# A change to a kernel

A Trainium2 kernel in Tile for eight cores. Each change is traced through the code before it is run; then its result is given, and at the end why.

## The inputs

From the reference program:

~~~python
kernel_name = 'mk_seq_postln_d1_jaxref_r4_859797'
~~~

The reference program's inputs, by name, type and shape, before any split over the cores:

~~~text
L0_attn_x: bfloat16 [2, 1024, 512]
L0_attn_Wq: bfloat16 [512, 512]
L0_attn_bq: bfloat16 [512]
L0_attn_Wk: bfloat16 [128, 512]
L0_attn_bk: bfloat16 [128]
L0_attn_Wv: bfloat16 [128, 512]
L0_attn_bv: bfloat16 [128]
L0_attn_Wo: bfloat16 [512, 512]
L0_attn_bo: bfloat16 [512]
L0_ffn_gate_w: bfloat16 [1408, 512]
L0_ffn_up_w: bfloat16 [1408, 512]
L0_ffn_down_w: bfloat16 [512, 1408]
L0_ffn_gate_s: bfloat16 [1408]
L0_ffn_up_s: bfloat16 [1408]
L0_ffn_down_s: bfloat16 [512]
~~~

## The kernel

This version passes the check below. Parts that the changes do not touch are left out, as marked.

~~~python
from collections import deque
import numpy as np
import concourse.bass as bass
import concourse.tile as tile
from concourse import mybir
from concourse.libnrt import PhysicalAddress, get_dma_mask_from_physical, logical_to_physical_core_id
F32 = mybir.dt.float32
BF = mybir.dt.bfloat16
FH = mybir.dt.float16
U32 = mybir.dt.uint32
I32 = mybir.dt.int32
AF = mybir.ActivationFunctionType
OP = mybir.AluOpType
AX = mybir.AxisListType
P = 128
D = 512
# ... lines 17 to 19 left out
QW = 0.4
def input_shard_spec():
    return {"L0_attn_x": ("core_a", None, None)}
def _tables():
    inv = 1.0 / 10000.0 ** (np.arange(0, 16, 2, dtype=np.float32) / np.float32(16))
    ang = np.arange(SEQ, dtype=np.float32)[:, None] * inv[None, :].astype(np.float32)
    c = np.concatenate([np.cos(ang), np.cos(ang)], -1)
    s = np.concatenate([-np.sin(ang), np.sin(ang)], -1)
    cs = np.stack([c, s], 1).astype(np.float32)
    return np.ascontiguousarray(cs.reshape(8, P, 32).transpose(1, 0, 2))
def kernel(tc, ins, outs):
    nc = tc.nc
    x = ins["L0_attn_x"]
    out = outs[0]
    rope_d = nc.inline_tensor(_tables(), name="rope_tab")
    id_d = nc.inline_tensor(np.eye(P, dtype=np.float16), name="ident_tab")
    from contextlib import ExitStack
    with ExitStack() as es, nc.allow_low_precision(reason="bf16 and fp16 operands"), nc.allow_non_contiguous_dma(reason="broadcast rows"):
        con = es.enter_context(tc.sbuf_pool(name="con", bufs=1))
# ... lines 39 to 46 stand in the diff
        wvT = con.tile([P, 4, 128], BF, name="wvT")
        wqT = [con.tile([P, 4, 256], BF, name=f"wqT{h}") for h in range(2)]
        woT = con.tile([P, 4, D], BF, name="woT")
        gT = con.tile([P, 4, INTER], BF, name="gT")
        uT = con.tile([P, 4, INTER], BF, name="uT")
        dT = con.tile([P, NI, D], BF, name="dT")
        xT0 = [con.tile([P, 4, 256], BF, name=f"xT0{j}") for j in range(2)]
        xT1 = con.tile([P, 4, 512], BF, name="xT1")
        xoT = [con.tile([P, 4, P], BF, name=f"xoT{t}") for t in range(2)]
        xown = [con.tile([P, D], BF, name=f"xown{t}") for t in range(2)]
        xob = [con.tile([P, D], BF, name=f"xob{t}") for t in range(2)]
        csq = con.tile([P, 2, 2, 16], F32, name="csq")
        cs = con.tile([P, 8, 2, 16], F32, name="cs")
        idh = con.tile([P, P], FH, name="idh")
        idb = con.tile([P, P], BF, name="idb")
        brow = con.tile([P, 768], BF, name="brow")
        bo_b = con.tile([P, D], BF, name="bo_b")
# ... lines 64 to 68 left out
        qB = con.tile([P, 256], F32, name="qB")
        ds_b = con.tile([P, D], BF, name="ds_b")
        dsh = con.tile([P, D], BF, name="dsh")
        Kn = [con.tile([P, 4, 2, 4, 32], FH, name=f"Kn{u}") for u in range(2)]
        Vn = [con.tile([P, 4, 8, 32], BF, name=f"Vn{u}") for u in range(2)]
        Qn = [con.tile([P, 2, 4, 4, 32], FH, name=f"Qn{t}") for t in range(2)]
        Qt = [con.tile([P, 2, 4, 32], FH, name=f"Qt{t}") for t in range(2)]
        KT = [con.tile([P, 2, 256], FH, name=f"KT{u}") for u in range(4)]
        QT = [[con.tile([P, 4, P], FH, name=f"QT{t}{g}") for g in range(2)] for t in range(2)]
        SUM = con.tile([P, 2, 2, 16], F32, name="SUM")
        onat = [con.tile([P, D], BF, name=f"onat{t}") for t in range(2)]
        n2 = [con.tile([P, 32], F32, name=f"n2_{t}") for t in range(2)]
        top = [con.tile([P, 1], F32, name=f"top_{t}") for t in range(2)]
        oh = [con.tile([P, 32], F32, name=f"oh_{t}") for t in range(2)]
        noh = [con.tile([P, 32], F32, name=f"noh_{t}") for t in range(2)]
        otop = [con.tile([P, D], BF, name=f"otop{t}") for t in range(2)]
        gath = [con.tile([P, 7, D], BF, name=f"gath{t}") for t in range(2)]
        x1c = [con.tile([P, D], BF, name=f"x1c{t}") for t in range(2)]
        z20 = con.tile([P, D], F32, name="z20")
        oT1 = con.tile([P, 4, P], BF, name="oT1")
# ... lines 89 to 91 left out
        flag = con.tile([1, 1], I32, name="flag")
        res = [con.tile([P, D], BF, name=f"res{t}") for t in range(2)]
        ms = es.enter_context(tc.manual_schedule())
# ... lines 95 to 100 left out
        nc.scalar.dma_start(csq[:].rearrange("p t c d -> p (t c d)"), rope_d[:, bass.ds(blk * 2, 2), :].rearrange("p t f -> p (t f)"))
# ... lines 102 to 108 left out
        nc.gpsimd.dma_start(brow[0:1, 0:512], ins["L0_attn_bq"][:].unsqueeze(0))
        nc.gpsimd.dma_start(brow[0:1, 512:640], ins["L0_attn_bk"][:].unsqueeze(0))
        nc.gpsimd.dma_start(brow[0:1, 640:768], ins["L0_attn_bv"][:].unsqueeze(0))
        nc.sync.dma_start_transpose(gT[:], ins["L0_ffn_gate_w"][:, :])
        nc.sync.dma_start(gs_b[:], ins["L0_ffn_gate_s"][:].unsqueeze(0).to_broadcast([P, INTER]))
        nc.sync.dma_start_transpose(uT[:], ins["L0_ffn_up_w"][:, :])
        nc.sync.dma_start(us_b[:], ins["L0_ffn_up_s"][:].unsqueeze(0).to_broadcast([P, INTER]))
        nc.sync.dma_start_transpose(dT[:], ins["L0_ffn_down_w"][:, :])
        nc.sync.dma_start(ds_b[:], ins["L0_ffn_down_s"][:].unsqueeze(0).to_broadcast([P, D]))
        nc.sync.dma_start(bo_b[:], ins["L0_attn_bo"][:].unsqueeze(0).to_broadcast([P, D]))
        nc.sync.dma_start_transpose(woT[:], ins["L0_attn_Wo"][:, :])
        nc.vector.memset(warm[:], 1.0)
        nc.vector.memset(ones[:], 0.0)
        nc.vector.memset(ones[0:1, :], 1.0)
        nc.vector.memset(zero[:], 0.0)
        nc.vector.memset(Kn[0][:], 0.0)
        nc.vector.memset(Kn[0][:, :, :, :, 16:17], 1.0)
        nc.vector.memset(Kn[0][:, :, :, :, 17:18], 64.0)
        nc.vector.memset(Qn[0][:], 0.0)
        nc.gpsimd.memset(Vn[0][:], 1.0)
        nc.gpsimd.memset(mhalf[:], -0.5)
# ... lines 130 to 135 stand in the diff
            for d in rhs.shape[1:]:
                n *= d
            cols[0] += n
            nc.tensor.matmul(out, lhsT=lhsT, rhs=rhs, start=start, stop=stop, **kw)
        def tr(out, in_, ident):
            cols[0] += P
            nc.tensor.transpose(out, in_, ident)
        def kv_mm(u, ps, h, tiles=(0, 1, 2, 3)):
            w = wkT if h == 0 else wvT
            for n, i in enumerate(tiles):
                xs = xT1[:, :, i * P : (i + 1) * P] if u else xT0[i // 2][:, :, (i % 2) * P : (i % 2 + 1) * P]
                for kt in range(4):
                    mm(ps[:, n, :], xs[:, kt, :], w[:, kt, :], kt == 0, False)
                mm(ps[:, n, :], ones[:], brow[:, 512 + h * 128 : 640 + h * 128], False, True)
        def v_copy(u, ps, eng):
            eng(Vn[u][:, :, :, 0:16], ps[:].rearrange("p t (h d) -> p t h d", d=16))
        def k_rope(u, ps, i0=0, n=4, between=None):
            kin = ps.rearrange("p t (h d) -> p t h d", d=16)
# ... lines 154 to 166 stand in the diff
                    tr(pt[:, gg, i, :], Kn[u][:, i0 + i, gg].rearrange("p j d -> p (j d)"), idh[:])
        def k_copy(u, pt, eng):
            eng(KT[u][:].rearrange("p g (t k) -> p g t k", k=P), pt)
# ... lines 170 to 176 stand in the diff
            mm(ps, ones[:], brow[:, gg * 256 : (gg + 1) * 256], False, True)
        def q_rope(t, gg, src):
# ... lines 179 to 208 stand in the diff
                nc.tensor.matmul(
                    s[:, i, :],
                    lhsT=KT[c // 2][32 * j : 32 * j + 32, gg, (c % 2) * P : (c % 2 + 1) * P],
# ... lines 212 to 229 stand in the diff
                nc.tensor.matmul(
                    o[32 * j : 32 * j + 32, :],
                    lhsT=Vn[c // 4][:, c % 4, gg * 4 + j, :],
# ... lines 233 to 409 stand in the diff
                nc.scalar.activation(y[:], lv[:], AF.Exp, scale=-0.5)
                return mv, y, nm
            y = wk.tile([P, 1], F32, name="rs_y")
            v = wk.tile([P, 1], F32, name="rs_v")
            nc.gpsimd.tensor_scalar(v[:], mv[:, 1:2], 1e-5, None, OP.add)
# ... lines 415 to 449 stand in the diff
                pg = ps_m.tile([P, 4, P], F32, tag="m", name="psg")
                pu = ps_m.tile([P, 4, P], F32, tag="m", name="psu")
                for (pw, w) in ((pg, gT), (pu, uT)):
                    for i in range(n):
                        for kt in range(4):
                            mm(pw[:, i, :], w[:, kt, (i0 + i) * P : (i0 + i + 1) * P], x1T[:, kt, :], (kt == 0), (kt == 3))
                            if kt % 2 == 1:
                                yield 0
# ... lines 458 to 464 stand in the diff
                mm(pf[:], hT[:, i, :], dT[:, i, :], False, (i == NI - 1))
                yield 0
            nc.scalar.copy(z2, pf[:])
            yield 0
        def safe_rows(t):
            sm = SUM[:, t].rearrange("p g h -> p (g h)")
            ge = wk.tile([P, 32], F32, name="okge")
            nc.gpsimd.tensor_scalar(ge[:], sm, 1e-30, None, OP.is_ge)
            if t == 0:
                nc.gpsimd.tensor_tensor(ge[:], ge[:], noh[0][:], OP.mult)
            le = wk.tile([P, 32], F32, name="okle")
            nc.gpsimd.tensor_scalar(le[:], sm, 1e34, None, OP.is_le)
            nc.gpsimd.tensor_tensor(okb[:, t, :], ge[:], le[:], OP.mult)
        def gen_safe0():
            safe_rows(0)
            yield 0
        def gen_ot1():
# ... lines 482 to 488 stand in the diff
                nc.gpsimd.tensor_tensor(xob[t][:], xown[t][:], bo_b[:], OP.add)
            for kt in range(4):
                nc.gpsimd.tensor_tensor(gT[:, kt, :], gT[:, kt, :], gs_b[:], OP.mult)
            for kt in range(4):
                nc.gpsimd.tensor_tensor(uT[:, kt, :], uT[:, kt, :], us_b[:], OP.mult)
            nc.gpsimd.tensor_scalar(dsh[:], ds_b[:], 0.5, None, OP.mult)
            for i in range(NI):
                nc.gpsimd.tensor_tensor(dT[:, i, :], dT[:, i, :], dsh[:], OP.mult)
            for t in range(2):
                nc.gpsimd.memset(gath[t][:], 0.0)
        nc.vector.tensor_copy(idb[:], idh[:])
        wt = ps_s.tile([P, 2, 512], F32, tag="sa", name="pswarm")
        def dummy(n):
# ... lines 502 to 508 stand in the diff
        dummy(6)
        ptx = ps_m.tile([P, 4, P], BF, tag="m", name="psx0")
        x_tr(0, ptx[:])
        dummy(2)
        psqa = ps_o.tile([P, 512], F32, tag="o", name="psqa")
        psqb = ps_s.tile([P, 2, 512], F32, tag="sb", name="psqb")
        q_mm(0, 0, psqa[:, 0:256])
        w_tr(wkT, wkn)
        q_mm(0, 1, psqb[:, 0, 0:256])
        q_rope(0, 0, psqa[:, 0:256])
        sq0 = wk.tile([P, 2, 4, 4, 16], F32, name="sq0")
        nc.scalar.copy(qB[:], psqb[:, 0, 0:256])
        for gg, src in ((1, qB[:]), (0, psqa[:, 0:256])):
            nc.scalar.activation(sq0[:, gg].rearrange("p r j d -> p j r d"), src.rearrange("p (j r d) -> p j r d", r=4, d=16), AF.Square)
        nc.scalar.dma_start(xown[1][:], xr[bass.ds(blk * 2 + 1, 1), :, :].rearrange("a p d -> p (a d)"))
        def n2_half(gg):
            nc.vector.tensor_reduce(n2[0][:, gg * 16 : gg * 16 + 16], sq0[:, gg].rearrange("p r j d -> p (r j) d"), AX.X, OP.add)
        n2_half(1)
        nc.gpsimd.memset(Kn[1][:], 0.0)
        nc.gpsimd.memset(Kn[1][:, :, :, :, 16:17], 1.0)
        nc.gpsimd.memset(Kn[1][:, :, :, :, 17:18], 64.0)
        nc.gpsimd.memset(Vn[1][:], 1.0)
        nc.gpsimd.memset(Qt[0][:], 0.0)
        nc.gpsimd.memset(Qn[1][:], 0.0)
        nc.gpsimd.memset(Qt[1][:], 0.0)
        dummy(2)
        pka = ps_m.tile([P, 2, 128], F32, tag="m", name="psk0a")
        kv_mm(0, pka, 0, (0, 1))
        k_rope(0, pka[:], 0, 2, lambda: n2_half(0))
        pkb = ps_m.tile([P, 2, 128], F32, tag="m", name="psk0b")
# ... lines 539 to 545 stand in the diff
        ptq = ps_o.tile([P, 4, P], FH, tag="o", name="psqt0")
        q_tr(0, 0, ptq)
        q_copy(0, 0, ptq[:], nc.vector.tensor_copy)
        pv0 = ps_m.tile([P, 4, 128], F32, tag="m", name="psv0")
        kv_mm(0, pv0[:, 0:2], 1, (0, 1))
# ... lines 551 to 612 stand in the diff
            c0 = cols[0]
# ... lines 614 to 621 stand in the diff
            zh = z1[h][:, 0, 0:256]
            mm(zh, idb[:], xob[1][:, h * 256 : (h + 1) * 256], True, False)
            for kt in range(2):
                mm(zh, oT1[:, kt, :], woT[:, kt, h * 256 : (h + 1) * 256], False, False)
        pt = ps_o.tile([P, 4, 4, 32], BF, tag="o", name="psob")
        for r in range(4):
            tr(pt[:, r].rearrange("p j d -> p (j d)"), obt[:, r * P : (r + 1) * P], idb[:])
        rec = wk.tile([P, 4, 4], F32, name="recf")
        nc.vector.reciprocal(rec[:], pt[:, :, :, 16])
        nc.vector.tensor_tensor(
            onat[1][:, 256:512].rearrange("p (j r d) -> p r j d", r=4, d=16), pt[:, :, :, 0:16],
            rec[:].unsqueeze(3).to_broadcast([P, 4, 4, 16]), OP.mult)
        nc.vector.tensor_copy(SUM[:, 1, 1, :].rearrange("p (r j) -> p r j", r=4), pt[:, :, :, 16])
        safe_rows(1)
        fill(1800)
        pt = ps_o.tile([P, 2, P], BF, tag="o", name="psot1")
        for kt in range(2):
            tr(pt[:, kt, :], onat[1][:, (kt + 2) * P : (kt + 3) * P], idb[:])
        nc.scalar.copy(oT1[:, 2:4, :], pt[:])
        nc.scalar.preload_act_table_set("natural_log_exp_and_others")
        fill(600)
        for h in range(2):
            for kt in (2, 3):
                mm(z1[h][:, 0, 0:256], oT1[:, kt, :], woT[:, kt, h * 256 : (h + 1) * 256], False, kt == 3)
        def ln_halves(dst, zs, mv, y, nm):
            nmy = wk.tile([P, 1], F32, name="nmy")
            nc.scalar.activation(nmy[:], nm[:], AF.Identity, scale=y[:])
            nc.scalar.activation(dst[:, 256:512], zs[1], AF.Identity, bias=nmy[:], scale=y[:])
            ln_apply(dst[:, 0:256], zs[0], mv, y)
        zs = [z1[h][:, 0, 0:256] for h in range(2)]
        stats = ln_stats(zs, "act")
        pc = ps_o.tile([1, 64], F32, tag="o", name="pscnt")
        nc.tensor.matmul(pc[:], lhsT=warm[:, 0:1], rhs=okb[:].rearrange("p t h -> p (t h)"), start=True, stop=True)
        nc.vector.tensor_reduce(flag[:], pc[:], AX.X, OP.add)
        ln_halves(x1c[1], zs, *stats)
        nc.scalar.preload_act_table_set("silu_and_others")
        fill(3000)
        x1T = wk.tile([P, 4, P], BF, name="x1T")
        trans4(x1T[:], x1c[1])
# ... lines 661 to 667 stand in the diff
        def proj(pw, w, i0, n):
            for i in range(n):
                for kt in range(4):
                    mm(pw[:, i, :], w[:, kt, (i0 + i) * P : (i0 + i + 1) * P], x1T[:, kt, :], (kt == 0), (kt == 3))
        sgs = []
        for (i0, n), pg in zip(chunks, pgs):
            proj(pg, gT, i0, n)
            sg = wk.tile([P, 4, P], F32, name="sg", bufs=3)
            nc.scalar.activation(sg[:, 0:n], pg[:, 0:n], AF.Silu)
            sgs.append(sg)
            if i0 == 0:
                lnorm(res[0][:], z20[:])
        nc.scalar.preload_act_table_set("natural_log_exp_and_others")
        for (i0, n), pu, sg in zip(chunks, pus, sgs):
            proj(pu, uT, i0, n)
            nc.vector.scalar_tensor_tensor(hT[:, i0 : i0 + n, :], sg[:, 0:n], 2.0, pu[:, 0:n], OP.mult, OP.mult)
        pf = [ps_m.tile([P, 256], F32, tag="m", name="psf") for h in range(2)]
        for h in range(2):
            mm(pf[h][:], idb[:], x1c[1][:, h * 256 : (h + 1) * 256], True, False)
            for i in range(8):
                mm(pf[h][:], hT[:, i, :], dT[:, i, h * 256 : (h + 1) * 256], False, False)
        for h in range(2):
            for i in range(8, NI):
                mm(pf[h][:], hT[:, i, :], dT[:, i, h * 256 : (h + 1) * 256], False, i == NI - 1)
# ... lines 692 to 694 left out
        with tc.If(good < P * 63):
            for t in range(2):
                nc.vector.memset(qheads(t)[:, :, 16:18], 0.0)
                mxs = wk.tile([P, 32, 2], F32, name="mxs")
                for rnd in range(2):
                    for gg in range(2):
                        pt = ps_m.tile([P, 4, P], FH, tag="m", name="psqf")
                        q_tr(t, gg, pt)
                        q_copy(t, gg, pt[:], nc.vector.tensor_copy)
                    if rnd == 1:
                        break
                    for gg in range(2):
                        for r in range(4):
                            for j in range(4):
                                for h in range(2):
                                    ps = ps_m.tile([P, 512], F32, tag="m", name="psmx")
                                    for i in range(2):
                                        nc.tensor.matmul(
                                            ps[:, i * 256 : (i + 1) * 256],
                                            lhsT=QT[t][gg][32 * j : 32 * j + 32, r, :],
                                            rhs=KT[2 * h + i][32 * j : 32 * j + 32, gg, :],
                                            start=True, stop=True,
                                        )
                                    k = gg * 16 + r * 4 + j
                                    nc.vector.tensor_reduce(mxs[:, k, h : h + 1], ps[:], AX.X, OP.max)
                    mneg = wk.tile([P, 32], F32, name="mneg")
                    nc.vector.tensor_tensor(mneg[:], mxs[:, :, 0], mxs[:, :, 1], OP.max)
                    nc.vector.tensor_scalar(mneg[:], mneg[:], -1.0, None, OP.mult)
                    nc.vector.tensor_scalar(qheads(t)[:, :, 17:18], mneg[:].unsqueeze(2), 1.0 / 64, None, OP.mult)
                    nc.vector.scalar_tensor_tensor(qheads(t)[:, :, 16:17], qheads(t)[:, :, 17:18], -64.0, mneg[:].unsqueeze(2), OP.mult, OP.add)
# ... lines 725 to 733 stand in the diff
                        pass
                for g in (gen_ln1(t), gen_ffn(t, z20[:])):
                    for _ in g:
                        pass
                rs = wk.tile([P, D], BF, name="rs")
                lnorm(rs[:], z20[:], "dve")
                nc.gpsimd.tensor_copy(res[t][:], rs[:])
        ov = out.rearrange("b (c t p) d -> p (b c) t d", t=2, p=P)
        def send(cc, t):
            for arm in tc.SwitchCoreId([mybir.EngineType.Pool]):
                node = arm.node_id_4
# ... lines 745 to 761 left out
~~~

## The check

Each version is built for the chip and then run in the instruction-level simulator with its race detector on. The run must end, and the outputs must be finite and agree with the reference within bounds. A version can fail by a data race, a semaphore race, a deadlock, NaN or inf, wrong values, a read of memory that it has not written, or a refusal by the build. The simulator fills memory that was never written with NaN and refuses most reads of bytes that still belong to an earlier tile. Tile gives a tile its slot at its first write; tiles of one tag take their slots in the order in which the code first writes them, while other ready work may be reordered; a deadlock over slots is found when the kernel is built.

## Change 1, to the kernel above

~~~diff
--- before.py
+++ after.py
@@ -39,8 +39,8 @@
         wk = es.enter_context(tc.sbuf_pool(name="wk", bufs=2))
         pp = es.enter_context(tc.sbuf_pool(name="pp", bufs=8))
         ps_s = es.enter_context(tc.psum_pool(name="ps_s", bufs=1))
-        ps_o = es.enter_context(tc.psum_pool(name="ps_o", bufs=1))
-        ps_m = es.enter_context(tc.psum_pool(name="ps_m", bufs=3))
+        ps_o = es.enter_context(tc.psum_pool(name="ps_o", bufs=2))
+        ps_m = es.enter_context(tc.psum_pool(name="ps_m", bufs=2))
         wkT = con.tile([P, 4, 128], BF, name="wkT")
         wkn = con.tile([P, D], BF, name="wkn")
         wvn = con.tile([P, D], BF, name="wvn")
@@ -130,6 +130,23 @@
         nc.gpsimd.memset(eps[:], 1e-5)
         junk = wk.tile([P, 1], BF, name="junk")
         nc.scalar.activation(junk[:], warm[:, 0:1], AF.Exp)
+        now = [0.0]
+        dve_end = [0.0]
+        class Dve:
+            def __getattr__(self, name):
+                op = getattr(nc.vector, name)
+                def call(*a, **k):
+                    src = a[1] if len(a) > 1 and hasattr(a[1], "dtype") else a[0]
+                    n = 1
+                    for d in src.shape[1:]:
+                        n *= d
+                    wide = src.dtype in (F32, U32, I32)
+                    dve_end[0] = max(dve_end[0], now[0] + 500) + n * (1.05 if wide else 0.55) + 130 + (64 if n > 64 else 0)
+                    return op(*a, **k)
+                return call
+        dve = Dve()
+        def after_dve(more=0):
+            return dve_end[0] + 250 + more
         cols = [0]
         def mm(out, lhsT, rhs, start, stop, **kw):
             n = 1
@@ -154,13 +171,13 @@
             ct = cs[:, 4 * u + i0 : 4 * u + i0 + n]
             t1 = wk.tile([P, 4, 8, 16], FH, name="t1")[:, 0:n]
             t2 = wk.tile([P, 4, 8, 16], FH, name="t2")[:, 0:n]
-            nc.vector.tensor_tensor(t2[:, :, :, 0:8], kin[:, :, :, 8:16], ct[:, :, 1, 0:8].unsqueeze(2).to_broadcast([P, n, 8, 8]), OP.mult)
-            nc.vector.tensor_tensor(t2[:, :, :, 8:16], kin[:, :, :, 0:8], ct[:, :, 1, 8:16].unsqueeze(2).to_broadcast([P, n, 8, 8]), OP.mult)
-            nc.vector.tensor_tensor(t1, kin, ct[:, :, 0].unsqueeze(2).to_broadcast([P, n, 8, 16]), OP.mult)
+            dve.tensor_tensor(t2[:, :, :, 0:8], kin[:, :, :, 8:16], ct[:, :, 1, 0:8].unsqueeze(2).to_broadcast([P, n, 8, 8]), OP.mult)
+            dve.tensor_tensor(t2[:, :, :, 8:16], kin[:, :, :, 0:8], ct[:, :, 1, 8:16].unsqueeze(2).to_broadcast([P, n, 8, 8]), OP.mult)
+            dve.tensor_tensor(t1, kin, ct[:, :, 0].unsqueeze(2).to_broadcast([P, n, 8, 16]), OP.mult)
             if between:
                 between()
             kout = Kn[u][:, i0 : i0 + n].rearrange("p t g j d -> p t (g j) d")[:, :, :, 0:16]
-            nc.vector.tensor_tensor(kout, t1, t2, OP.add)
+            dve.tensor_tensor(kout, t1, t2, OP.add)
         def k_tr(u, i0, pt):
             for i in range(2):
                 for gg in range(2):
@@ -170,7 +187,7 @@
         def x_tr(t, pt):
             for kt in range(4):
                 tr(pt[:, kt, :], xown[t][:, kt * P : (kt + 1) * P], idb[:])
-            nc.vector.tensor_copy(xoT[t][:], pt)
+            dve.tensor_copy(xoT[t][:], pt)
         def q_mm(t, gg, ps):
             for kt in range(4):
                 mm(ps, xoT[t][:, kt, :], wqT[gg][:, kt, :], (kt == 0), False)
@@ -179,30 +196,34 @@
             qin = src.rearrange("p (h d) -> p h d", d=16)
             t1 = wk.tile([P, 16, 16], FH, name="tq1")
             t2 = wk.tile([P, 16, 16], FH, name="tq2")
-            nc.vector.tensor_tensor(t2[:, :, 0:8], qin[:, :, 8:16], csq[:, t, 1, 0:8].unsqueeze(1).to_broadcast([P, 16, 8]), OP.mult)
-            nc.vector.tensor_tensor(t2[:, :, 8:16], qin[:, :, 0:8], csq[:, t, 1, 8:16].unsqueeze(1).to_broadcast([P, 16, 8]), OP.mult)
-            nc.vector.tensor_tensor(t1[:], qin, csq[:, t, 0].unsqueeze(1).to_broadcast([P, 16, 16]), OP.mult)
+            dve.tensor_tensor(t2[:, :, 0:8], qin[:, :, 8:16], csq[:, t, 1, 0:8].unsqueeze(1).to_broadcast([P, 16, 8]), OP.mult)
+            dve.tensor_tensor(t2[:, :, 8:16], qin[:, :, 0:8], csq[:, t, 1, 8:16].unsqueeze(1).to_broadcast([P, 16, 8]), OP.mult)
+            dve.tensor_tensor(t1[:], qin, csq[:, t, 0].unsqueeze(1).to_broadcast([P, 16, 16]), OP.mult)
             a = t1[:].rearrange("p (j r) d -> p j r d", r=4)
             b = t2[:].rearrange("p (j r) d -> p j r d", r=4)
             o = Qn[t][:, gg].rearrange("p r j d -> p j r d")[:, :, :, 0:16]
-            nc.vector.tensor_tensor(o, a, b, OP.add)
+            dve.tensor_tensor(o, a, b, OP.add)
         def qheads(t):
             return Qn[t][:].rearrange("p g r j d -> p (g r j) d")
         def q_norm(t, sq):
-            nc.vector.tensor_reduce(n2[t][:], sq[:], AX.X, OP.add)
-            nc.vector.tensor_reduce(top[t][:], n2[t][:], AX.X, OP.max)
+            dve.tensor_reduce(n2[t][:], sq[:], AX.X, OP.add)
+            dve.tensor_reduce(top[t][:], n2[t][:], AX.X, OP.max)
         def q_shift(t):
-            nc.vector.tensor_reduce(top[t][:], n2[t][:], AX.X, OP.max)
+            dve.tensor_reduce(top[t][:], n2[t][:], AX.X, OP.max)
             ohm = wk.tile([P, 32], F32, name="ohm")
-            nc.vector.tensor_scalar(ohm[:], n2[t][:], top[t][:], -30000.0, OP.is_ge, OP.mult)
-            nc.vector.scalar_tensor_tensor(qheads(t)[:, :, 16:17], n2[t][:].unsqueeze(2), -QW, ohm[:].unsqueeze(2), OP.mult, OP.add)
+            dve.tensor_scalar(ohm[:], n2[t][:], top[t][:], -30000.0, OP.is_ge, OP.mult)
+            dve.scalar_tensor_tensor(qheads(t)[:, :, 16:17], n2[t][:].unsqueeze(2), -QW, ohm[:].unsqueeze(2), OP.mult, OP.add)
         def q_tr(t, gg, pt):
             for r in range(4):
                 tr(pt[:, r, :], Qn[t][:, gg, r].rearrange("p j d -> p (j d)"), idh[:])
         def q_copy(t, gg, pt, eng):
             eng(QT[t][gg][:], pt)
+        steps = [(0, 0, c) for c in range(4)] + [(0, 1, c) for c in range(8)] + [(0, 0, c) for c in range(4, 8)]
+        steps += [(1, gg, c) for gg in range(2) for c in range(8)]
+        def unit(m):
+            return steps[m][0] * 2 + steps[m][1]
         def scores(m, h):
-            t, gg, c = m // 16, (m // 8) % 2, m % 8
+            t, gg, c = steps[m]
             s = ps_s.tile([P, 2, 512], F32, tag="sa" if h == 0 else "sb", name="pss")
             for i in range(2):
                 j = 2 * h + i
@@ -212,18 +233,20 @@
                     rhs=QT[t][gg][32 * j : 32 * j + 32].rearrange("p r q -> p (r q)"),
                     start=True, stop=True,
                 )
+            now[0] += 904
             e = pp.tile([P, 2, 512], BF, tag="e", name="e")
             nc.scalar.activation(e[:], s[:], AF.Exp, scale=0.25)
             return e
+        qdone, locked = [0], [False]
         otile = {}
         obs = {}
         ready = [False, False]
         def get_o(m):
-            if m // 8 not in otile:
-                otile[m // 8] = ps_o.tile([P, 512], F32, tag="o", name="pso")
-            return otile[m // 8]
+            if unit(m) not in otile:
+                otile[unit(m)] = ps_o.tile([P, 512], F32, tag="o", name="pso")
+            return otile[unit(m)]
         def pv(m, ea, eb):
-            gg, c = (m // 8) % 2, m % 8
+            t, gg, c = steps[m]
             o = get_o(m)
             for j in range(4):
                 e = ea if j < 2 else eb
@@ -233,177 +256,183 @@
                     rhs=e[:, j % 2, :],
                     start=(c == 0), stop=(c == 7), tile_position=(0, 32 * j), skip_group_check=True,
                 )
-        def gen_kv():
+        def gen_kvq():
+            pt = ps_m.tile([P, 4, P], BF, tag="m", name="psx1")
+            x_tr(1, pt[:])
+            yield 0
             pk1 = ps_m.tile([P, 4, 128], F32, tag="m", name="psk1")
             kv_mm(1, pk1[:, 0:2], 0, (0, 1))
             yield 0
             kv_mm(1, pk1[:, 2:4], 0, (2, 3))
             k_rope(1, pk1[:])
-            yield 0
+            kdone = after_dve()
+            yield 0
+            ps = ps_m.tile([P, D], F32, tag="m", name="psq")
+            q_mm(1, 0, ps[:, 0:256])
+            q_rope(1, 0, ps[:, 0:256])
+            yield 0
+            q_mm(1, 1, ps[:, 256:512])
+            yield min(kdone, 10500)
+            pt = ps_m.tile([P, 2, 2, 2, P], FH, tag="m", name="pskt1")
+            for i in range(2):
+                k_tr(1, 2 * i, pt[:, i])
+                k_copy(2 + i, pt[:, i], dve.tensor_copy)
+            kdone = after_dve()
+            q_rope(1, 1, ps[:, 256:512])
+            yield min(kdone, 14000)
             pv1 = ps_m.tile([P, 4, 128], F32, tag="m", name="psv1")
             kv_mm(1, pv1[:, 0:2], 1, (0, 1))
             yield 0
             kv_mm(1, pv1[:, 2:4], 1, (2, 3))
-            yield 0
-            for i in range(2):
-                pt = ps_m.tile([P, 2, 2, P], FH, tag="m", name="pskt1")
-                k_tr(1, 2 * i, pt)
-                k_copy(2 + i, pt[:], nc.vector.tensor_copy)
-            v_copy(1, pv1, nc.vector.tensor_copy)
-            q_rope(0, 1, qB[:])
+            v_copy(1, pv1, dve.tensor_copy)
             yield 0
         def gen_k0b():
             kv_mm(0, pv0[:, 2:4], 1, (2, 3))
-            v_copy(0, pv0, nc.vector.tensor_copy)
+            v_copy(0, pv0, dve.tensor_copy)
             yield 0
             ptb = ps_m.tile([P, 2, 2, P], FH, tag="m", name="pskt0b")
             k_tr(0, 2, ptb)
-            k_copy(1, ptb[:], nc.vector.tensor_copy)
+            k_copy(1, ptb[:], dve.tensor_copy)
+            q_rope(0, 1, qB[:])
+            qdone[0] = after_dve()
             yield 0
         def gen_q0b():
+            yield min(qdone[0], 5000)
             pt = ps_m.tile([P, 4, P], FH, tag="m", name="psqt")
             q_tr(0, 1, pt)
-            q_copy(0, 1, pt[:], nc.vector.tensor_copy)
+            q_copy(0, 1, pt[:], dve.tensor_copy)
             yield 0
         def gen_topscore(t, out):
-            nc.vector.tensor_scalar(oh[t][:], n2[t][:], top[t][:], None, OP.is_ge)
+            dve.tensor_scalar(oh[t][:], n2[t][:], top[t][:], None, OP.is_ge)
             q = qheads(t)[:, :, 0:16]
             qm = wk.tile([P, 2, 4, 4, 16], FH, name="qm")
-            nc.vector.tensor_tensor(qm[:].rearrange("p g r j d -> p (g r j) d"), q, oh[t][:].unsqueeze(2).to_broadcast([P, 32, 16]), OP.mult)
-            yield -2
+            dve.tensor_tensor(qm[:].rearrange("p g r j d -> p (g r j) d"), q, oh[t][:].unsqueeze(2).to_broadcast([P, 32, 16]), OP.mult)
+            yield 0
             for gg in range(2):
-                nc.vector.tensor_reduce(Qt[t][:, gg, :, 0:16], qm[:, gg].rearrange("p r j d -> p j d r"), AX.X, OP.add)
-            yield -4
+                dve.tensor_reduce(Qt[t][:, gg, :, 0:16], qm[:, gg].rearrange("p r j d -> p j d r"), AX.X, OP.add)
+            yield after_dve()
             pt = ps_m.tile([P, 2, P], FH, tag="m", name="pstop")
             for gg in range(2):
                 tr(pt[:, gg, :], Qt[t][:, gg].rearrange("p j d -> p (j d)"), idh[:])
             qtt = wk.tile([P, 2, P], FH, name="qtt")
-            nc.vector.tensor_copy(qtt[:], pt[:])
-            yield 2
+            dve.tensor_copy(qtt[:], pt[:])
+            yield after_dve()
             mx = wk.tile([P, 2], F32, name="mx")
+            locked[0] = t == 0
             for h in range(2):
                 ps = ps_m.tile([P, 512], F32, tag="m", name=f"pstops{h}")
                 out.append(ps)
                 for i in range(2):
                     for gg in range(2):
                         mm(ps[:, i * 256 : (i + 1) * 256], qtt[:, gg, :], KT[2 * h + i][:, gg, :], (gg == 0), (gg == 1))
-                nc.vector.tensor_reduce(mx[:, h : h + 1], ps[:], AX.X, OP.max)
+                dve.tensor_reduce(mx[:, h : h + 1], ps[:], AX.X, OP.max)
                 yield 0
             out.append(mx)
         def gen_q1():
-            pt = ps_m.tile([P, 4, P], BF, tag="m", name="psx1")
-            x_tr(1, pt[:])
-            yield 2
-            ps = ps_m.tile([P, D], F32, tag="m", name="psq")
-            for gg in range(2):
-                q_mm(1, gg, ps[:, gg * 256 : (gg + 1) * 256])
-                yield 0
-            for gg in range(2):
-                q_rope(1, gg, ps[:, gg * 256 : (gg + 1) * 256])
-                yield -2
             q = qheads(1)[:, :, 0:16]
             sq = wk.tile([P, 32, 16], BF, name="sq1")
-            nc.vector.tensor_tensor(sq[:], q, q, OP.mult)
+            dve.tensor_tensor(sq[:], q, q, OP.mult)
             q_norm(1, sq)
-            yield -2
+            yield 0
             out = []
             yield from gen_topscore(1, out)
             mx = out[2]
             mt = wk.tile([P, 1], F32, name="mt")
-            nc.vector.tensor_tensor(mt[:], mx[:, 0:1], mx[:, 1:2], OP.max)
+            dve.tensor_tensor(mt[:], mx[:, 0:1], mx[:, 1:2], OP.max)
             a = wk.tile([P, 32], F32, name="sa")
-            nc.vector.tensor_scalar(a[:], n2[1][:], QW, None, OP.mult)
+            dve.tensor_scalar(a[:], n2[1][:], QW, None, OP.mult)
             b = wk.tile([P, 32], F32, name="sb")
-            nc.vector.scalar_tensor_tensor(b[:], a[:], mt[:], oh[1][:], OP.subtract, OP.mult)
-            nc.vector.tensor_tensor(qheads(1)[:, :, 16:17], b[:].unsqueeze(2), a[:].unsqueeze(2), OP.subtract)
-            yield -3
+            dve.scalar_tensor_tensor(b[:], a[:], mt[:], oh[1][:], OP.subtract, OP.mult)
+            dve.tensor_tensor(qheads(1)[:, :, 16:17], b[:].unsqueeze(2), a[:].unsqueeze(2), OP.subtract)
+            yield after_dve()
             for gg in range(2):
                 pt = ps_m.tile([P, 4, P], FH, tag="m", name="psqt")
                 q_tr(1, gg, pt)
-                q_copy(1, gg, pt[:], nc.vector.tensor_copy)
+                q_copy(1, gg, pt[:], dve.tensor_copy)
                 yield 0
             ready[1] = True
         def gen_top0():
             t = 0
-            nc.vector.tensor_scalar(noh[t][:], n2[t][:], top[t][:], None, OP.is_lt)
+            dve.tensor_scalar(noh[t][:], n2[t][:], top[t][:], None, OP.is_lt)
             out = []
             yield from gen_topscore(t, out)
             mx = out[2]
             nm = wk.tile([P, 1], F32, name="nm")
-            nc.vector.tensor_scalar(nm[:], mx[:, 0:1], mx[:, 1:2], -0.25, OP.max, OP.mult)
-            yield -2
+            dve.tensor_scalar(nm[:], mx[:, 0:1], mx[:, 1:2], -0.25, OP.max, OP.mult)
+            yield 0
             et = wk.tile([P, 2, 512], BF, name="et")
             for h in range(2):
                 nc.scalar.activation(et[:, h, :], out[h][:], AF.Exp, bias=nm[:], scale=0.25)
-            yield -3
+            locked[0] = False
+            yield max(after_dve(), now[0]) + 2000
             pt = ps_m.tile([P, 8, P], BF, tag="m", name="pset")
             for c in range(8):
                 tr(pt[:, c, :], et[:, c // 4, (c % 4) * P : (c % 4 + 1) * P], idb[:])
             eT = wk.tile([P, 8, P], BF, name="eT")
-            nc.vector.tensor_copy(eT[:], pt[:])
-            yield 2
+            dve.tensor_copy(eT[:], pt[:])
+            yield after_dve()
             po = ps_m.tile([P, 8, 17], F32, tag="m", name="psot")
             for c in range(8):
                 mm(po[:], eT[:, c, :], Vn[c // 4][:, c % 4, :, 0:17], (c == 0), (c == 7))
                 if c == 3:
                     yield 0
             rt = wk.tile([P, 8], F32, name="rt")
-            nc.vector.reciprocal(rt[:], po[:, :, 16])
+            dve.reciprocal(rt[:], po[:, :, 16])
             ot = wk.tile([P, 8, 16], BF, name="ot")
-            nc.vector.tensor_tensor(ot[:], po[:, :, 0:16], rt[:].unsqueeze(2).to_broadcast([P, 8, 16]), OP.mult)
+            dve.tensor_tensor(ot[:], po[:, :, 0:16], rt[:].unsqueeze(2).to_broadcast([P, 8, 16]), OP.mult)
             for gg in range(2):
                 a = ot[:, gg * 4 : gg * 4 + 4].unsqueeze(2).to_broadcast([P, 4, 4, 16])
                 w = oh[t][:, gg * 16 : gg * 16 + 16].rearrange("p (r j) -> p j r", r=4).unsqueeze(3).to_broadcast([P, 4, 4, 16])
-                nc.vector.tensor_tensor(otop[t][:, gg * 256 : (gg + 1) * 256].rearrange("p (j r d) -> p j r d", r=4, d=16), a, w, OP.mult)
+                dve.tensor_tensor(otop[t][:, gg * 256 : (gg + 1) * 256].rearrange("p (j r d) -> p j r d", r=4, d=16), a, w, OP.mult)
             ready[0] = True
             yield 0
         def gen_fin(t, gg, apart):
             ob = obs[t * 2 + gg]
-            yield -2
+            yield after_dve()
             while apart and not ready[0]:
                 yield None
             pt = ps_m.tile([P, 4, 4, 32], BF, tag="m", name="psob")
             for r in range(4):
                 tr(pt[:, r].rearrange("p j d -> p (j d)"), ob[:, r * P : (r + 1) * P], idb[:])
-            nc.vector.tensor_copy(SUM[:, t, gg, :].rearrange("p (r j) -> p r j", r=4), pt[:, :, :, 16])
+            dve.tensor_copy(SUM[:, t, gg, :].rearrange("p (r j) -> p r j", r=4), pt[:, :, :, 16])
             rec = wk.tile([P, 16], F32, name="rec")
-            nc.vector.tensor_scalar(rec[:], SUM[:, t, gg, :], 1e-35, None, OP.max)
-            nc.vector.reciprocal(rec[:], rec[:])
+            dve.tensor_scalar(rec[:], SUM[:, t, gg, :], 1e-35, None, OP.max)
+            dve.reciprocal(rec[:], rec[:])
             if apart:
-                nc.vector.tensor_tensor(rec[:], rec[:], noh[t][:, gg * 16 : gg * 16 + 16], OP.mult)
+                dve.tensor_tensor(rec[:], rec[:], noh[t][:, gg * 16 : gg * 16 + 16], OP.mult)
             ov_ = onat[t][:, gg * 256 : (gg + 1) * 256]
-            nc.vector.tensor_tensor(
+            dve.tensor_tensor(
                 ov_.rearrange("p (j r d) -> p r j d", r=4, d=16), pt[:, :, :, 0:16],
                 rec[:].rearrange("p (r j) -> p r j", r=4).unsqueeze(3).to_broadcast([P, 4, 4, 16]), OP.mult)
             if apart:
-                nc.vector.tensor_tensor(ov_, ov_, otop[t][:, gg * 256 : (gg + 1) * 256], OP.add)
-            yield 2
+                dve.tensor_tensor(ov_, ov_, otop[t][:, gg * 256 : (gg + 1) * 256], OP.add)
+            yield after_dve()
         def rsqrt_dve(var):
             v = wk.tile([P, 1], F32, name="rs_v")
-            nc.vector.tensor_scalar(v[:], var, 1e-5, None, OP.add)
+            dve.tensor_scalar(v[:], var, 1e-5, None, OP.add)
             b = wk.tile([P, 1], U32, name="rs_b")
-            nc.vector.tensor_scalar(b[:], v[:].bitcast(U32), 1, None, OP.logical_shift_right)
+            dve.tensor_scalar(b[:], v[:].bitcast(U32), 1, None, OP.logical_shift_right)
             y = wk.tile([P, 1], F32, name="rs_y")
-            nc.vector.tensor_scalar(y[:].bitcast(I32), b[:].bitcast(I32), -1.0, float(0x5F3759DF), OP.mult, OP.add)
+            dve.tensor_scalar(y[:].bitcast(I32), b[:].bitcast(I32), -1.0, float(0x5F3759DF), OP.mult, OP.add)
             for _ in range(2):
                 a = wk.tile([P, 1], F32, name="rs_a")
-                nc.vector.tensor_scalar(a[:], y[:], y[:], v[:], OP.mult, OP.mult)
-                nc.vector.tensor_scalar(a[:], a[:], -0.5, 1.5, OP.mult, OP.add)
+                dve.tensor_scalar(a[:], y[:], y[:], v[:], OP.mult, OP.mult)
+                dve.tensor_scalar(a[:], a[:], -0.5, 1.5, OP.mult, OP.add)
                 y2 = wk.tile([P, 1], F32, name="rs_y")
-                nc.vector.tensor_scalar(y2[:], y[:], a[:], None, OP.mult)
+                dve.tensor_scalar(y2[:], y[:], a[:], None, OP.mult)
                 y = y2
             return y
         def ln_stats(zs, how="pool"):
             st = wk.tile([P, len(zs), 6], F32, name=f"st{len(zs)}")
             for i, z in enumerate(zs):
-                nc.vector.bn_stats(st[:, i, :], z)
+                dve.bn_stats(st[:, i, :], z)
             mv = wk.tile([P, 2], F32, name="mv")
-            nc.vector.bn_aggr(mv[:], st[:])
+            dve.bn_aggr(mv[:], st[:])
             if how == "dve":
                 return mv, rsqrt_dve(mv[:, 1:2])
             if how == "act":
                 nm = wk.tile([P, 1], F32, name="nm1")
-                nc.vector.tensor_scalar(nm[:], mv[:, 0:1], -1.0, None, OP.mult)
+                dve.tensor_scalar(nm[:], mv[:, 0:1], -1.0, None, OP.mult)
                 lv = wk.tile([P, 1], F32, name="rs_l")
                 nc.scalar.activation(lv[:], mv[:, 1:2], AF.Ln, bias=eps[:])
                 y = wk.tile([P, 1], F32, name="rs_y")
@@ -415,35 +444,35 @@
             nc.gpsimd.tensor_tensor(y[:], v[:], mhalf[:], OP.pow)
             return mv, y
         def ln_apply(dst, z, mv, y):
-            nc.vector.tensor_scalar(dst, z, mv[:, 0:1], y[:], OP.subtract, OP.mult)
+            dve.tensor_scalar(dst, z, mv[:, 0:1], y[:], OP.subtract, OP.mult)
         def lnorm(dst, z, how="pool"):
             ln_apply(dst, z, *ln_stats([z], how))
         def trans4(dst, src):
             pt = ps_m.tile([P, 4, P], BF, tag="m", name="pst4")
             for kt in range(4):
                 tr(pt[:, kt, :], src[:, kt * P : (kt + 1) * P], idb[:])
-            nc.vector.tensor_copy(dst, pt[:])
+            dve.tensor_copy(dst, pt[:])
         def gen_ln1(t):
             oT = wk.tile([P, 4, P], BF, name="oT")
             trans4(oT[:], onat[t])
-            yield 2
+            yield after_dve()
             ps = ps_m.tile([P, D], F32, tag="m", name="psy")
             for kt in range(4):
                 mm(ps[:], oT[:, kt, :], woT[:, kt, :], (kt == 0), (kt == 3))
             z = wk.tile([P, D], F32, name="z")
-            nc.vector.tensor_tensor(z[:], ps[:], xob[t][:], OP.add)
+            dve.tensor_tensor(z[:], ps[:], xob[t][:], OP.add)
             lnorm(x1c[t][:], z[:], "dve")
-            yield 4
+            yield after_dve()
         def silu_gate(pg, n):
             th = wk.tile([P, 4, P], F32, name="th")
             nc.scalar.activation(th[:, 0:n], pg[:, 0:n], AF.Tanh, scale=0.5)
             sg = wk.tile([P, 4, P], F32, name="sg", bufs=3)
-            nc.vector.scalar_tensor_tensor(sg[:, 0:n], th[:, 0:n], 1.0, pg[:, 0:n], OP.add, OP.mult)
+            dve.scalar_tensor_tensor(sg[:, 0:n], th[:, 0:n], 1.0, pg[:, 0:n], OP.add, OP.mult)
             return sg
         def gen_ffn(t, z2):
             x1T = wk.tile([P, 4, P], BF, name="x1T")
             trans4(x1T[:], x1c[t])
-            yield 1
+            yield after_dve()
             hT = wk.tile([P, NI, P], BF, name="hT")
             for i0 in range(0, NI, 4):
                 n = min(4, NI - i0)
@@ -458,7 +487,8 @@
                         if pw is pu and i == 0:
                             sg = silu_gate(pg, n)
                         if pw is pu and i == n - 1:
-                            nc.vector.tensor_tensor(hT[:, i0 : i0 + n, :], sg[:, 0:n], pu[:, 0:n], OP.mult)
+                            dve.tensor_tensor(hT[:, i0 : i0 + n, :], sg[:, 0:n], pu[:, 0:n], OP.mult)
+            yield after_dve()
             pf = ps_m.tile([P, D], F32, tag="m", name="psf")
             mm(pf[:], idb[:], x1c[t][:], True, False)
             for i in range(NI):
@@ -482,7 +512,7 @@
             pt = ps_m.tile([P, 2, P], BF, tag="m", name="psot1")
             for kt in range(2):
                 tr(pt[:, kt, :], onat[1][:, kt * P : (kt + 1) * P], idb[:])
-            nc.vector.tensor_copy(oT1[:, 0:2, :], pt[:])
+            dve.tensor_copy(oT1[:, 0:2, :], pt[:])
             yield 0
         def folds():
             for t in range(2):
@@ -502,7 +532,7 @@
             for _ in range(n):
                 nc.tensor.matmul(wt[:, 1, :], lhsT=zero[:], rhs=warm[:], start=True, stop=True)
         def w_tr(dst, w):
-            pt = ps_m.tile([P, 4, P], BF, tag="m", name="pswt")
+            pt = ps_o.tile([P, 4, P], BF, tag="o", name="pswt")
             for kt in range(4):
                 tr(pt[:, kt, :], w[:, kt * P : (kt + 1) * P], idb[:])
             nc.scalar.copy(dst[:], pt[:])
@@ -539,7 +569,7 @@
         kv_mm(0, pkb, 0, (2, 3))
         q_shift(0)
         w_tr(wvT, wvn)
-        pta = ps_m.tile([P, 2, 2, P], FH, tag="m", name="pskt0a")
+        pta = ps_s.tile([P, 2, 2, P], FH, tag="sb", name="pskt0a")
         k_tr(0, 0, pta)
         k_copy(0, pta[:], nc.scalar.copy)
         dummy(1)
@@ -551,62 +581,67 @@
         k_rope(0, pkb[:], 2, 2)
         folds()
         lanes = []
-        def slot():
+        def slot(m):
             for l in list(lanes):
-                if l[1] == 0:
-                    n = next(l[0], "end")
-                    if n == "end":
-                        lanes.remove(l)
-                        continue
-                    if n is None:
-                        continue
-                    l[1] = n if n >= 0 else -1 - n
+                if l[1] > now[0] or (locked[0] and l is not main):
+                    continue
+                n = next(l[0], "end")
+                print('DBG', m, round(now[0]), lanes.index(l), n, round(dve_end[0]))
+                if n == "end":
+                    lanes.remove(l)
+                    continue
+                if n is not None:
+                    l[1] = n
                     return True
             return False
-        def window(m, want=700, least=768):
-            for l in lanes:
-                if l[1] > 0:
-                    l[1] -= 1
+        credit = [0]
+        def window(m, h):
+            credit[0] = min(credit[0] + (800 if m < 8 else 600), 800)
             c0 = cols[0]
-            while cols[0] - c0 < want and slot():
-                pass
-            short = least - (cols[0] - c0)
-            if short > 0 and (m % 8 or m == 0):
+            while credit[0] > 0 and slot(m):
+                credit[0] -= cols[0] - c0
+                used[0] += cols[0] - c0
+                c0 = cols[0]
+            if h == 0:
+                return
+            short = 768 - used[0]
+            used[0] = 0
+            if short > 0 and (steps[m][2] or m == 0):
                 o = get_o(m)
-                first = not started.get(m // 8)
+                first = not started.get(unit(m))
                 while short > 0:
                     n = min(512, max(short, 128))
                     nc.tensor.matmul(o[:, 0:n], lhsT=zero[:], rhs=warm[:, 0:n], start=first, stop=first, skip_group_check=True)
                     short -= n
+        used = [0]
         def chain(*gs):
             for g in gs:
                 yield from g
         started = {}
-        lanes.append([chain(gen_k0b(), gen_kv(), gen_q0b(), gen_q1()), 0])
-        lanes.append([gen_top0(), 7])
+        dve_end[0] = 1300
+        main = [chain(gen_k0b(), gen_q0b(), gen_kvq(), gen_q1(), gen_top0()), 0]
+        lanes.append(main)
         es_ = {}
         es_[0] = (scores(0, 0), scores(0, 1))
         for m in range(32):
-            if m % 2 == 1 or m < 4:
-                window(m)
+            window(m, 0)
             if m + 1 < 32:
                 na = scores(m + 1, 0)
-            window(m)
+            window(m, 1)
             if m + 1 < 32:
                 es_[m + 1] = (na, scores(m + 1, 1))
             if m % 2 == 1:
                 for mm_ in (m - 1, m):
                     pv(mm_, *es_.pop(mm_))
-                started[m // 8] = True
-            if m % 8 == 7 and m < 31:
-                t, gg = m // 16, (m // 8) % 2
-                ob = wk.tile([P, 512], BF, name="ob")
-                nc.vector.tensor_copy(ob[:], otile[m // 8][:])
-                obs[m // 8] = ob
-                if m == 7:
-                    lanes.append([gen_fin(0, 0, True), 0])
-                elif m == 15:
-                    lanes.append([chain(gen_fin(0, 1, True), gen_safe0(), gen_ln1(0), gen_ffn(0, z20[:])), 0])
+                started[unit(m)] = True
+            if steps[m][2] == 7 and m < 31:
+                ob = wk.tile([P, 512], BF, name="ob", bufs=3)
+                dve.tensor_copy(ob[:], otile[unit(m)][:])
+                obs[unit(m)] = ob
+                if unit(m) == 1:
+                    lanes.append([gen_fin(0, 1, True), 0])
+                elif unit(m) == 0:
+                    lanes.append([chain(gen_fin(0, 0, True), gen_safe0(), gen_ln1(0), gen_ffn(0, z20[:])), 0])
                 else:
                     lanes.insert(0, [chain(gen_fin(1, 0, False), gen_ot1()), 0])
         def fill(n):
@@ -614,8 +649,8 @@
             while lanes and cols[0] - c0 < n:
                 for l in lanes:
                     l[1] = 0
-                slot()
-        obt = wk.tile([P, 512], BF, name="ob")
+                slot(32)
+        obt = wk.tile([P, 512], BF, name="obt")
         nc.scalar.copy(obt[:], otile[3][:])
         z1 = [ps_s.tile([P, 2, 512], F32, tag=tg, name="psz") for tg in ("sa", "sb")]
         for h in range(2):
@@ -661,7 +696,7 @@
         fill(1 << 30)
         hT = wk.tile([P, NI, P], BF, name="hT")
         chunks = [(0, 4), (4, 4), (8, 3)]
-        pgs = [ps_m.tile([P, 4, P], F32, tag="m", name="psg") for _ in chunks]
+        pgs = [po_.tile([P, 4, P], F32, tag=tg, name="psg") for po_, tg in ((ps_m, "m"), (ps_m, "m"), (ps_o, "o"))]
         pus = [ps_s.tile([P, 2, 512], F32, tag="sa", name="psu"), ps_s.tile([P, 2, 512], F32, tag="sb", name="psu"), ps_o.tile([P, 512], F32, tag="o", name="psu")]
         pus = [pus[0][:, 0, :], pus[1][:, 0, :], pus[2][:]]
         pus = [a.rearrange("p (i q) -> p i q", q=P) for a in pus]
@@ -725,9 +760,9 @@
                 for gg in range(2):
                     otile.pop(t * 2 + gg)
                     for c in range(8):
-                        m = t * 16 + gg * 8 + c
+                        m = steps.index((t, gg, c))
                         pv(m, scores(m, 0), scores(m, 1))
-                    ob = wk.tile([P, 512], BF, name="ob")
+                    ob = wk.tile([P, 512], BF, name="ob", bufs=3)
                     nc.vector.tensor_copy(ob[:], otile[t * 2 + gg][:])
                     obs[t * 2 + gg] = ob
                     for _ in gen_fin(t, gg, False):
~~~

### Trace

1. Hunks in order.
   - Pools: `ps_o` goes from 1 to 2 slots, `ps_m` from 3 to 2.
   - New: `now`, `dve_end`, and a `Dve` wrapper that forwards to `nc.vector`.
   - Helpers: `nc.vector` becomes `dve`.
   - `steps`/`unit` reorder the score chunks.
   - `gen_kvq`: q of tile 1 is merged into the kv lane, and `pskt1` covers one whole bank.
   - `gen_top0` now follows `gen_q1`; `locked` is added.
   - `pswt` moves to tag "o", `pskt0a` to "sb".
   - `slot`, `window` and lanes are driven by credit and model time, with a print.
   - `ob` gets bufs=3, `obt` its own name, and the third `psg` moves to "o".
   - The fallback uses `steps.index`.

2. PSUM space. "sa" and "sb" are [P,2,512] F32, two banks each: 4. `ps_o` 2 and `ps_m` 2 make 8, the full count. `pskt1` is 2·2·2·128·2 = 2048 bytes, one bank. SBUF growth is a few KiB (`ob`, `obt`); the total cannot be formed because lines are left out.

3. Wrapper. Every operand in position 1 is an access pattern with dtype and shape; `return op(*a, **k)` passes the operation through. `main` and `used` are bound before `slot` or `window` runs. `print('DBG', ...)` runs before `lanes.remove(l)`, so `lanes.index(l)` finds its element.

4. Setup slots. "m": ptx, pka, pkb, pv0. Does pv0 find a slot? pka was read out by `k_rope(0, pka[:], 0, 2, ...)` before, so yes. "o": psqa, pswt, pswt, ptq; the readers of each are emitted before the slot returns. "sb": psqb is read by `nc.scalar.copy(qB[:], ...)`, pskt0a by `nc.scalar.copy`, then scores take it.

5. Is every KT, QT and Vn chunk written before its scores? Model time at trip m is 1808(m+1), plus 904 for h=1.
   - m=0: pv0's second half (1280 columns, credit 800 to -480), then KT[1] and q_rope(0,1).
   - m=1: `yield min(qdone[0], 5000)` stops until m=2 (5424), where QT[0][1] and psx1 are emitted.
   - `scores(4, 0)`, the first to need QT[0][1], is issued in trip 3. In order.
   - m=2,3: psk1 and k_rope. m=4,5: psq halves. m=5 h=1 (11752 against at most 10500): KT[2], KT[3].
   - steps[8] is (0,1,4), scored in trip 7. In order.
   - kdone is about 13450, so psv1 starts at m=6 h=1 and `v_copy(1, pv1, dve.tensor_copy)` is emitted at m=7 h=0. Its first use is `pv(8)` in trip 9.

6. gen_q1: m=8 emits squares and the reductions; pstop at m=10, pstops0/1 at m=11, QT[1][0] and QT[1][1] at m=13. `scores(16, 0)` comes in trip 15. That closes the reads of tile 1.

7. O slots. otile[0] opens at m=1, otile[1] at m=5, both slots. otile[1] is copied at m=11, otile[0] at m=15, so otile[2] (m=16/17) and otile[3] (m=24/25) each find one. Units 0 and 1 finish at steps[15] and steps[11]; the lanes chosen by `unit(m) == 1` and `unit(m) == 0` match. In `pv`, c=0 starts each unit before c=4.

8. Slot cycle in "m" with two slots. gen_top0 holds pstops0 and pstops1 across yields. Can another lane hold one? Both fin lanes spin on `while apart and not ready[0]: yield None`, and nothing of gen_ffn(0) is emitted before that. `locked` ends after the exps at m=18. No third tile there.

9. gen_ffn holds pg and pu together at exactly two yields per chunk: pu, i=0, kt=1 and kt=3, since `silu_gate(pg, n)` follows. A psob, psot1 or pst4 emitted there would need a third slot while pg's reader stands later on DVE, behind that tile's own copy. That would be a deadlock, so the exact order matters.
   - pset at m=20, psot and ready[0] at m=21.
   - m=21 h=1: main ends, fin(0,1) emits psob; m=22 fin(0,0).
   - m=23 h=1: gen_ln1's pst4, then `ob` of unit 2 and lane fin(1,0) inserted first.
   - m=24 h=0: fin(1,0) yields to about 46681. h=1 (46104): psy, 2048 columns, credit -1248; DVE model end about 50114, so the lane sleeps until 50364.
   - m=26 h=0: credit 552, fin(1,0) emits psob; it sleeps until about 51130.
   - m=27 h=0 (50624): gen_ffn's pst4, sleep until about 51850. h=1 (51528): gen_ot1's psot1.
   - m=28 h=0: first psg step.
   So psob and psot1 are both before the first pg.

10. The last candidate is `trans4(x1T[:], x1c[1])` after `fill(3000)`. FFN steps are 256 columns. Windows from m=28 give 4,2,2,3,2,2,3,2 = 20 steps. `fill(1800)` takes 8 (7·256 = 1792 falls short), `fill(600)` 3, `fill(3000)` 12: 43 steps. Chunks have 16, 16 and 12 yields; chunk 2's pu begins at step 39, and 39 and 40 are the dangerous yields. At 43 silu_gate has been emitted (entering step 41), so only pu is held and pst4 takes pg's slot. Three steps of margin. Then `fill(1 << 30)` finishes the lane: pu, pf, copy.

11. Tail. Two pgs in "m" follow pf's `nc.scalar.copy(z2, pf[:])`. pgs[2] and pus[2] take the two "o" slots, with pscnt read by the flag reduction. The psf pair follows the Silu reads of pgs[0] and pgs[1]. z1 in "sa"/"sb" is read by `ln_halves` before pus.

12. Banks. Is `q_mm(1, 1, ps[:, 256:512])` beside `q_rope(1, 0, ps[:, 0:256])` a collision, one bank, PE write and DVE read? The two share one tile, and Tile serialises same-bank pairs of two engines within a tensor. The `start` there clears the bank's has_written bits, as the Trainium skill states under PSUM, but the first group has already ended. The pskt1 halves are of the same kind.

13. Live e tiles: at an odd trip six of eight slots. `ob`: units 1, 0, 2 in three slots. In the fallback, `steps.index((t, gg, c))` keeps c ascending, and each psum tile is read before its slot is taken again.

14. Weighing. No read ahead of its write and no slot cycle appear on the emitted order. The riskiest new access is pst4 after `fill(3000)` with two "m" slots, closed by `sg = silu_gate(pg, n)` emitted at step 41. What remains is arithmetic slips in the model times and the lines left out. The forecast is that it passes, with a slot deadlock as the alternative.

Verdict before the run: it passes the check (chance of passing: 77 in 100).

### Result

The version passed the check.

## Why change 1 passed

A near version deadlocked:

~~~text
concourse.bass_interp.DeadlockException: Deadlock detected!
Tile psob_952 (needed by I-953, InstMatmult from kernel.py::159) is waiting for a slot of tag 'm' of pool 'ps_m' (bufs=2); all of that tag's slots are held by pstops0_910, pstops1_931.
If the tiles on a line above must be live at the same time, raise bufs= for their tag or give some of them another tag.
Core 0, ins I-954, InstMatmult from kernel.py::159 deadlocked waiting for instruction I-953, InstMatmult from kernel.py::159 to start in instruction I-954
Core 0, ins I-955, InstMatmult from kernel.py::159 deadlocked waiting for instruction I-954, InstMatmult from kernel.py::159 to start in instruction I-955
[cut]
~~~

From that version to this one:

~~~diff
--- before.py
+++ after.py
@@ -238,5 +238,5 @@
             nc.scalar.activation(e[:], s[:], AF.Exp, scale=0.25)
             return e
-        qdone = [0]
+        qdone, locked = [0], [False]
         otile = {}
         obs = {}
@@ -257,5 +257,8 @@
                     start=(c == 0), stop=(c == 7), tile_position=(0, 32 * j), skip_group_check=True,
                 )
-        def gen_kv():
+        def gen_kvq():
+            pt = ps_m.tile([P, 4, P], BF, tag="m", name="psx1")
+            x_tr(1, pt[:])
+            yield 0
             pk1 = ps_m.tile([P, 4, 128], F32, tag="m", name="psk1")
             kv_mm(1, pk1[:, 0:2], 0, (0, 1))
@@ -263,15 +266,23 @@
             kv_mm(1, pk1[:, 2:4], 0, (2, 3))
             k_rope(1, pk1[:])
-            done = after_dve()
-            yield 0
+            kdone = after_dve()
+            yield 0
+            ps = ps_m.tile([P, D], F32, tag="m", name="psq")
+            q_mm(1, 0, ps[:, 0:256])
+            q_rope(1, 0, ps[:, 0:256])
+            yield 0
+            q_mm(1, 1, ps[:, 256:512])
+            yield min(kdone, 10500)
+            pt = ps_m.tile([P, 2, 2, 2, P], FH, tag="m", name="pskt1")
+            for i in range(2):
+                k_tr(1, 2 * i, pt[:, i])
+                k_copy(2 + i, pt[:, i], dve.tensor_copy)
+            kdone = after_dve()
+            q_rope(1, 1, ps[:, 256:512])
+            yield min(kdone, 14000)
             pv1 = ps_m.tile([P, 4, 128], F32, tag="m", name="psv1")
             kv_mm(1, pv1[:, 0:2], 1, (0, 1))
             yield 0
             kv_mm(1, pv1[:, 2:4], 1, (2, 3))
-            yield min(done, 12000)
-            for i in range(2):
-                pt = ps_m.tile([P, 2, 2, P], FH, tag="m", name="pskt1")
-                k_tr(1, 2 * i, pt)
-                k_copy(2 + i, pt[:], dve.tensor_copy)
             v_copy(1, pv1, dve.tensor_copy)
             yield 0
@@ -308,4 +319,5 @@
             yield after_dve()
             mx = wk.tile([P, 2], F32, name="mx")
+            locked[0] = t == 0
             for h in range(2):
                 ps = ps_m.tile([P, 512], F32, tag="m", name=f"pstops{h}")
@@ -318,14 +330,4 @@
             out.append(mx)
         def gen_q1():
-            pt = ps_m.tile([P, 4, P], BF, tag="m", name="psx1")
-            x_tr(1, pt[:])
-            yield after_dve()
-            ps = ps_m.tile([P, D], F32, tag="m", name="psq")
-            for gg in range(2):
-                q_mm(1, gg, ps[:, gg * 256 : (gg + 1) * 256])
-                yield 0
-            for gg in range(2):
-                q_rope(1, gg, ps[:, gg * 256 : (gg + 1) * 256])
-                yield 0
             q = qheads(1)[:, :, 0:16]
             sq = wk.tile([P, 32, 16], BF, name="sq1")
@@ -362,5 +364,6 @@
             for h in range(2):
                 nc.scalar.activation(et[:, h, :], out[h][:], AF.Exp, bias=nm[:], scale=0.25)
-            yield max(after_dve(), now[0]) + 2500
+            locked[0] = False
+            yield max(after_dve(), now[0]) + 2000
             pt = ps_m.tile([P, 8, P], BF, tag="m", name="pset")
             for c in range(8):
@@ -581,5 +584,5 @@
         def slot(m):
             for l in list(lanes):
-                if l[1] > now[0]:
+                if l[1] > now[0] or (locked[0] and l is not main):
                     continue
                 n = next(l[0], "end")
@@ -594,5 +597,5 @@
         credit = [0]
         def window(m, h):
-            credit[0] = min(credit[0] + (550 if m < 4 else 400), 700)
+            credit[0] = min(credit[0] + (800 if m < 8 else 600), 800)
             c0 = cols[0]
             while credit[0] > 0 and slot(m):
@@ -617,5 +620,6 @@
         started = {}
         dve_end[0] = 1300
-        lanes.append([chain(gen_k0b(), gen_q0b(), gen_kv(), gen_q1(), gen_top0()), 0])
+        main = [chain(gen_k0b(), gen_q0b(), gen_kvq(), gen_q1(), gen_top0()), 0]
+        lanes.append(main)
         es_ = {}
         es_[0] = (scores(0, 0), scores(0, 1))
~~~

Easiest place to break: `gen_top0` holds `pstops0` and `pstops1`, both slots of tag "m", until `nc.scalar.activation(et[:, h, :], out[h][:], AF.Exp, bias=nm[:], scale=0.25)` reads them, and it yields in between. Any "m" tile that another lane emits there needs a third slot. The near version's message shows this: `psob_952` waits while `pstops0_910` and `pstops1_931` hold bufs=2. The two tiles are those of `gen_top0`: in `gen_q1` the reduction emitted next to the matmuls is the last reader. The lane is `gen_fin(1, 0, False)`: the tile-0 lanes stop at `while apart and not ready[0]`, and `ready[0]` is set only after the exps. Likely the queued scores behind psob on PE then keep ACT from reaching those exps.

Two printed differences prevent it. `locked[0] = t == 0` with `if l[1] > now[0] or (locked[0] and l is not main):` stops every other lane until `locked[0] = False`. Higher credit (800, then 600, instead of 550, then 400) and the q work moved into `gen_kvq` also run the hold earlier: by the code's own counts it spans trips 16 to 18, while `gen_fin(1, 0, False)` is added only at trip 23. On that order the lock is a second guard; a version with the lock alone removed was not run.

The deciding rule, all of a tag's slots held while a further tile of it is needed, comes from the message.

On a chip. No chip run of this version is shown, and a pass in the simulator leaves that open.

The trace in hindsight. Step 8 decided it: pstops hold both slots and no third tile enters; step 9 supplies the missing fact that unit 2's lane appears only at m=23. Step 8 names only the two lanes that spin on `ready[0]`; the lane that does not spin, the near version's culprit, is left to step 9, which does not state what it would do during the hold of pstops0 and pstops1. Recounted and standing: 11752, 13450, 50114, the 20 window steps, the 43 steps before `trans4(x1T[:], x1c[1])`, and silu_gate entering at step 41. The pass settles for the checker the doubts of step 14 about model times and left-out lines.

To carry over. When a change cuts a PSUM tag to two slots and interleaves generators on one emitted order, list every yield at which one generator holds both slots, and check which other lanes can emit a tile of that tag before the reader that frees one is emitted.
